# Conditioned top-2 mixture of experts with a shared expert

A Trainium2 kernel in raw Bass, and a series of changes to it. Each change is traced through the code, then its result is given.

The kernel gathers one conditioning matrix per batch entry, spreads them into the block-diagonal `cond_diag`, and multiplies the tokens by it on the tensor engine. Scores from a gate pick two of eight experts per token; Pool ranks the experts and gathers their rows into slots, and accumulating DMAs add the weighted results into `out`, while a shared expert serves all tokens. Each fp32 product with `w1` or `w2` is three matmuls on high and low parts: ACT or Pool makes the high part, the vector engine subtracts it to make the low part. SP streams weights into single raw buffers (`w1_raw`, `w2_raw`), which are split into pairs of buffers chosen by parity. The engines are ordered by hand-counted semaphores: an engine waits for a cumulative count that a named number of earlier instructions must have raised.

## The inputs

The reference program's inputs, by name, type and shape:

~~~text
x: float32 [32, 32, 256]
itok_B_1_198: int32 [32]
L0_cond_weights: float32 [200, 32, 32]
L0_ffn_gate_w: float32 [256, 8]
L0_ffn_w1: float32 [8, 256, 1024]
L0_ffn_b1: float32 [8, 1024]
L0_ffn_w2: float32 [8, 1024, 256]
L0_ffn_b2: float32 [8, 256]
L0_ffn_wd: float32 [8, 256, 32]
L0_ffn_wu: float32 [8, 32, 256]
L0_ffn_sw1: float32 [256, 1024]
L0_ffn_sb1: float32 [1024]
L0_ffn_sw2: float32 [1024, 256]
L0_ffn_sb2: float32 [256]
L0_ffn_swd: float32 [256, 32]
L0_ffn_swu: float32 [32, 256]
~~~

## The kernel

This version passes the check below. Parts that the changes do not touch are left out, as marked.

~~~python
from contextlib import ExitStack
import concourse.bass as bass
from concourse import mybir
F32 = mybir.dt.float32
F32R = mybir.dt.float32r
BF16 = mybir.dt.bfloat16
I32 = mybir.dt.int32
U32 = mybir.dt.uint32
ALU = mybir.AluOpType
ACT = mybir.ActivationFunctionType
AX_X = mybir.AxisListType.X
P = 128
B, C, D = 32, 32, 256
T = B * C
NT = T // P
SPT = P // C
E, K = 8, 2
H = 4 * D
RANK = 32
CAP = int(T * 1.25 / E)
SLOTS = K * CAP
SHARED_SCALE = 0.2
KD = D // P
NF = H // P
HT = NF + 1
HALF = T // 2
HTILES = HALF // P
QUARTER = HALF // 2
QTILES = QUARTER // P
EARLY = HTILES + QTILES
LAST = E + 2
ROW = D + 4
VALUES = 5
ST = (SLOTS + P - 1) // P
ST_ROWS = [min(P, SLOTS - s * P) for s in range(ST)]
LEAST = K * T // E
TILES = [ST] * (E - 1) + [LEAST // P]
SCATTERS = sum(TILES)
CHUNKS = 4
LATE_LO = 1
FC = H // CHUNKS
FT = NF // CHUNKS
FEW = 2 * P + P // 4
STEP = P // 8
COUNT_AT = 4
MAP_AT = 2
TOKENS_AFTER = (3, 4, 5, 6)
ROWS_FROM = E // 2
STEPS_AT = (2, 4)
SIZES = [FEW - STEP * sum(r >= s for s in STEPS_AT) for r in range(E)]
WARM_UP = 6
ON_DVE, ON_ACT, ON_POOL = ((1, 0), (1, 1)), ((0, 3), (0, 2), (1, 3)), ((0, 1), (0, 0), (1, 2))
OUT_OF_REACH = -1.0e30
PAST_END = float(1 << 20)
N_BIAS1, N_SBIAS1 = E * NF, NF
N_BIAS = N_BIAS1 + N_SBIAS1
LOW = 3 * RANK
LOW_GATE = LOW + 2 * E
def build(nc, x, itok, cond_w, gate_w, w1, b1, w2, b2, wd, wu, sw1, sb1, sw2, sb2, swd, swu, out, slot_rows, cond_rows):
    with ExitStack() as ctx:
        def sb(name, shape, dt=F32):
            return ctx.enter_context(nc.sbuf_tensor(name, shape, dt))
        def bank(name):
            return ctx.enter_context(nc.psum_tensor(name, [P, 512], F32))
        def sem(name):
            return ctx.enter_context(nc.semaphore(name))
# ... lines 67 to 171 left out
        x_rows_out = [sem(f"x_rows_out{h}") for h in range(2)]
        spare_out = sem("spare_out")
        base_out = sem("base_out")
        combined = sem("combined")
        consts = sem("consts")
        ident_made = sem("ident_made")
        empty_made = sem("empty_made")
        diag_zero = sem("diag_zero")
        cond_turned = sem("cond_turned")
        diag_dve = sem("diag_dve")
        diag_act = sem("diag_act")
        diag_pool = sem("diag_pool")
        xct_made = sem("xct_made")
        xct_hi = sem("xct_hi")
        xct_lo = sem("xct_lo")
        xct_kept = sem("xct_kept")
        rows_made = sem("rows_made")
        rows_copied = sem("rows_copied")
        rows_zero = sem("rows_zero")
# ... lines 191 to 245 left out
        swd_v = swd.rearrange("(k p) r -> p k r", p=P)
        sw2_v = sw2.rearrange("(t p) f -> p t f", p=P)
        x_rows = slot_rows.rearrange("a b -> (a b)")[0:T * D].rearrange("(t f) -> t f", f=D)
        x_rows_v = x_rows.rearrange("(t p) f -> p t f", p=P)
        w1_v = w1.rearrange("e (k p) f -> e p k f", p=P)
        w2_v = w2.rearrange("e (t p) f -> e p t f", p=P)
        wd_v = wd.rearrange("e (k p) r -> e p k r", p=P)
        def hid_count(u, j):
            return u * HT + (j + 1) - (1 if u == LAST else 0)
        def diag_part(half, g):
            d = slice(half * (C // 2), (half + 1) * (C // 2))
            return cond_diag[g * C:(g + 1) * C, :, g * C + d.start:g * C + d.stop], diag_v[:, g, :, d]
        def hid_before(v):
            return v * HT
        def wd_pair(v, par):
            if v > 0:
                return wd_h[par][:, :, :, :], wd_l[par][:, :, :, :]
            return [w[:, :, 0:LOW].rearrange("p k (g r) -> p k g r", g=3) for w in (low_gate_h, low_gate_l)]
        def made_count(u, j):
            if u == 1 and j == 0:
                return 2
            return hid_count(u, j) + (1 if u == 0 and j > 0 else 0)
        def hid_banks(u):
            if u == 0:
                six = [hid_ps[2], y_ps[1], y_ps[0], hid_ps[0], hid_ps[1], turn_ps[1]]
                return six + six[:HT - len(six)]
            if u == 1:
                return [row_ps] + [hid_ps[j % 3] for j in range(1, HT)]
            return turn_ps + hid_ps + turn_ps[:1] + hid_ps
        def hid_bank(u, j):
            return hid_banks(u)[j]
        def held_by(u, j):
            tiles = [i for i in range(1 if u == LAST else 0, j) if hid_banks(u)[i] is hid_banks(u)[j]]
            return tiles[-1] if tiles else None
        token_bank = [hid_bank(0, j) for j in TOKENS_AFTER]
        rows_bank = [y_ps[0], y_ps[1], row_ps]
        def rows_tiles(e):
            return [ST - 1] * (TILES[e] == ST) + list(range(ST - 1))
        TURNED_AT = 2
        def y_before(v):
            return EARLY + sum(KD if e < ROWS_FROM else TILES[e] for e in range(v - 2))
        block = ctx.enter_context(nc.Block())
        @block.sync
        def _(sp):
            at_rank = {}
            def load_first(v):
# ... lines 292 to 299 left out
                for g in range(3):
                    sp.dma_start(wu_raw[g * RANK:(g + 1) * RANK, :], wu[e] if v <= E else swu).then_inc(wu_in, 16)
                sp.dma_start(wu_raw[LOW:LOW + 2, :],
                             (b2[e] if v <= E else sb2).partition_broadcast(2)).then_inc(wu_in, 16)
                sp.wait_ge(w1_lo, v * CHUNKS)
                sp.dma_start(w1_raw[:, :, :], w1_v[e] if v <= E else sw1_v).then_inc(w1_in, 16)
            def load_second(v):
                sp.wait_ge(w2_lo, v * CHUNKS)
                sp.dma_start(w2_raw[:, :, :], w2_v[at_rank[v]] if v <= E else sw2_v).then_inc(w2_in, 16)
            sp.dma_start(itok_col[:, :], itok.rearrange("(b a) -> b a", a=1)).then_inc(itok_in, 16)
            sp.dma_start(x_in[:, 0:HTILES, :], x_v[:, 0:HTILES, :]).then_inc(x_loaded[0], 16)
            sp.dma_start(gate_raw[:, :, :], gate_w.rearrange("(k p) e -> p k e", p=P)).then_inc(gate_in, 16)
            sp.dma_start(wd_raw[:, :, :], swd_v).then_inc(wd_in, 16)
            sp.wait_ge(cond_in, 16)
            sp.dma_start(x_in[:, HTILES:NT, :], x_v[:, HTILES:NT, :]).then_inc(x_loaded[1], 16)
            sp.dma_start(w1_raw[:, :, 0:H // 2], sw1_v[:, :, 0:H // 2]).then_inc(w1_in, 16)
            sp.dma_start(w1_raw[:, :, H // 2:H], sw1_v[:, :, H // 2:H]).then_inc(w1b_in, 16)
            sp.dma_start(w2_raw[:, :, :], sw2_v).then_inc(w2_in, 16)
            for g in range(3):
                sp.dma_start(wu_raw[g * RANK:(g + 1) * RANK, :], swu).then_inc(wu_in, 16)
            sp.wait_ge(rows_zero, 1)
            sp.dma_start(wu_raw[LOW:LOW + 2, :], sb2.partition_broadcast(2)).then_inc(wu_in, 16)
            for h in range(2):
                sp.wait_ge(rows_copied, (h + 1) * NT // 4)
                half = slice(h * HTILES, (h + 1) * HTILES)
                sp.dma_start(x_rows_v[:, half, :], token_row[:, half, :]).then_inc(x_rows_out[h], 16)
            load_first(1)
            load_second(1)
# ... lines 328 to 348 left out
        def _(pool):
            pool.memset(ident[:, :], 0.0).then_inc(ident_made, 1)
            pool.wait_ge(ident_made, 1)
            pool.affine_select(out=ident[:, :], in_=ident[:, :], compare_op=ALU.not_equal, fill=1.0, base=0,
                               pattern=[[-1, P]], channel_multiplier=1).then_inc(ident_made, 1)
            pool.memset(ones[:, :], 1.0).then_inc(consts, 1)
            pool.wait_ge(itok_in, 16)
            pool.indirect_dma_start(
                out=cond_g[:, :], out_offset=None, in_=cond_v,
                in_offset=bass.IndirectOffsetOnAxis(ap=itok_col[:, 0:1].bitcast(U32), axis=0)).then_inc(cond_in, 16)
            pool.memset(empty_row[:, :], 0.0).then_inc(empty_made, 1)
            pool.iota(rank_of[:, :, :], pattern=[[0, NT], [-1, E]], base=E, channel_multiplier=0,
                      allow_small_or_imprecise_dtypes=True).then_inc(consts, 1)
            pool.wait_ge(consts, 2)
            pool.affine_select(out=before[:, :], in_=ones[:, :], compare_op=ALU.is_gt, fill=0.0, base=0,
                               pattern=[[1, P]], channel_multiplier=-1).then_inc(consts, 1)
            pool.iota(place_number[:, :], pattern=[[1, P]], base=0, channel_multiplier=0,
                      allow_small_or_imprecise_dtypes=True).then_inc(consts, 1)
            pool.iota(tile_number[:, :, :, :], pattern=[[0, NT], [0, K], [1, ST]], base=0, channel_multiplier=0,
                      allow_small_or_imprecise_dtypes=True).then_inc(consts, 1)
            pool.iota(spare_row[:, :, :], pattern=[[0, E], [P, ST]], base=T + 1, channel_multiplier=1,
                      allow_small_or_imprecise_dtypes=True).then_inc(consts, 1)
            pool.iota(values[:, :, :, 0], pattern=[[0, NT], [0, K]], base=1, channel_multiplier=1,
                      allow_small_or_imprecise_dtypes=True).then_inc(consts, 1)
            pool.iota(values[:, :, :, 1], pattern=[[1, NT], [0, K]], base=0, channel_multiplier=0,
                      allow_small_or_imprecise_dtypes=True).then_inc(consts, 1)
            for i in range(2):
                pool.memset(slot_in[i][:, ST - 1, :], 0.0).then_inc(consts, 1)
            pool.iota(row_of[:, :, :], pattern=[[1, E], [0, E]], base=0, channel_multiplier=0,
                      allow_small_or_imprecise_dtypes=True).then_inc(consts, 1)
            pool.iota(col_of[:, :, :], pattern=[[0, E], [1, E]], base=0, channel_multiplier=0,
                      allow_small_or_imprecise_dtypes=True).then_inc(consts, 1)
            def wd_hi_part(v, par):
                if v >= 2:
                    pool.wait_ge(hid_made, hid_before(v))
                pool.wait_ge(wd_in, 16 * (v + 1))
                pool.tensor_copy(wd_pair(v, par)[0], wd_raw[:, :, :].unsqueeze(2).to_broadcast(
                    [P, KD, 3, RANK])).then_inc(wd_hi, 1)
            def wu_hi_part(v, par):
                if v >= 2:
                    pool.wait_ge(y_made, y_before(v))
                pool.wait_ge(wu_in, 64 * (v + 1))
                pool.tensor_copy(wu_s[par][:, :], wu_raw[:, :]).then_inc(wu_hi, 1)
            def gather(e, par):
                if e >= 2:
                    pool.wait_ge(slots_turned, (e - 1) * KD)
                for s in range(TILES[e]):
                    n = ST_ROWS[s]
                    pool.indirect_dma_start(
                        out=slot_in[par][0:n, s, :], out_offset=None, in_=x_rows,
                        in_offset=bass.IndirectOffsetOnAxis(ap=slot_src[0:n, e, s:s + 1].bitcast(U32),
                                                            axis=0)).then_inc(slots_in[par], 16)
            def combine(e, par):
                pool.wait_ge(y_weighted, e * ST + 1)
                if e > 0:
                    pool.wait_ge(combined, e * (16 * ST))
                for i, s in enumerate(rows_tiles(e) if e >= ROWS_FROM else range(ST)):
                    n = ST_ROWS[s]
                    if i > 0:
                        pool.wait_ge(y_weighted, e * ST + i + 1)
                    pool.indirect_dma_start(
                        out=out, out_offset=bass.IndirectOffsetOnAxis(ap=slot_tok[0:n, e, s:s + 1].bitcast(U32), axis=0),
                        in_=y_row[0:n, s, :], in_offset=None,
                        compute_op=ALU.add).then_inc(combined, 16)
            wd_hi_part(0, 0)
            pool.wait_ge(wd_hi, 1)
            pool.wait_ge(diag_zero, 1)
            for i, (half, g) in enumerate(ON_POOL):
                pool.wait_ge(cond_turned, half + 1)
                pool.tensor_copy(*diag_part(half, g)).then_inc(diag_pool, 1)
                pool.wait_ge(diag_pool, i + 1)
            pool.wait_ge(w2_in, 16)
            for c in range(CHUNKS):
                pool.tensor_copy(w2_h[0][:, c * FT:(c + 1) * FT, :],
                                 w2_raw[:, c * FT:(c + 1) * FT, :]).then_inc(w2_hi, 1)
            wu_hi_part(0, 0)
            ranks = [0]
            def rank(ins):
                ranks[0] += 1
                ins.then_inc(ranking, 1)
                pool.wait_ge(ranking, ranks[0])
            def rank_experts():
                pool.wait_ge(used_copied, 1)
                pool.wait_ge(consts, 12)
                rank(pool.tensor_scalar(count16[:, :, :], used_raw[:, :, :], float(CAP), float(E), ALU.min, ALU.mult))
                rank(pool.tensor_tensor(tie[:, :], count16[:, 0, :], count16[:, 1, :], ALU.add))
# ... lines 435 to 461 left out
            def period(e, par):
                if e + 2 < E:
                    gather(e + 2, par)
                if e + 2 <= E:
                    wd_hi_part(e + 2, par)
                wu_hi_part(e + 2, par)
                if e == 1:
                    pool.wait_ge(base_out, 48)
                    pool.wait_ge(spare_out, 16)
                if e > 0:
                    combine(e - 1, 1 - par)
# ... lines 473 to 476 left out
        def _(act):
# ... lines 478 to 480 left out
            def w1_chunk(v, par, c):
                if c == 0:
                    act.wait_ge(w1_in, 16 * (v + 1))
                act.activation(w1_h[par][:, :, c * FC:(c + 1) * FC], w1_raw[:, :, c * FC:(c + 1) * FC],
                               ACT.Copy).then_inc(w1_hi, 1)
            def w2_chunk(v, par, c):
                if c == 0:
                    act.wait_ge(w2_in, 16 * (v + 1))
                    if v >= 2:
                        act.wait_ge(y_made, y_before(v))
                act.activation(w2_h[par][:, c * FT:(c + 1) * FT, :], w2_raw[:, c * FT:(c + 1) * FT, :],
                               ACT.Copy).then_inc(w2_hi, 1)
            act.wait_ge(warm_set, 1)
            act.activation(warm_act[:, :], warm_act[:, :], ACT.Gelu)
            act.wait_ge(gate_in, 16)
            act.activation(low_gate_h[:, :, LOW:LOW + E], gate_raw[:, :, :], ACT.Copy).then_inc(gate_hi, 1)
            act.wait_ge(diag_zero, 1)
            for half, g in ON_ACT:
                act.wait_ge(cond_turned, half + 1)
                act.activation(*diag_part(half, g), ACT.Copy).then_inc(diag_act, 1)
            act.wait_ge(bias_turned, 1)
            act.activation(bias_t[:, :], row_ps[:, 0:N_BIAS], ACT.Copy).then_inc(bias_ready, 1)
            def xct_hi_half(h):
                for k in range(KD):
                    act.wait_ge(xct_made, h * KD + k + 1)
                    src = hid_ps[k] if h == 0 else turn_ps[k]
                    act.activation(xct_h[:, k, h * HALF:(h + 1) * HALF], src[:, :], ACT.Copy).then_inc(xct_hi, 1)
            def copy_rows(b):
                act.wait_ge(rows_made, b + 1)
                act.activation(token_row[:, 2 * b:2 * b + 2, :],
                               token_bank[b][:, :].rearrange("p (t f) -> p t f", t=2), ACT.Copy).then_inc(rows_copied, 1)
            def keep_xct(h):
                for k in range(KD):
                    act.wait_ge(xct_lo, h * KD + k + 1)
                    src = hid_ps[k] if h == 0 else turn_ps[k]
                    act.activation(xct_f[:, k, h * HALF:(h + 1) * HALF], src[:, :], ACT.Copy).then_inc(xct_kept, 1)
            xct_hi_half(0)
            xct_hi_half(1)
# ... lines 519 to 521 left out
            def gelu_tile(u, j, n, bias):
                act.wait_ge(hid_made, made_count(u, j))
                if u == 1 and j == 0:
                    act.wait_ge(y_made, HTILES)
                if u == 0 and j < 3:
                    pass
                else:
                    act.wait_ge(hid_split, hid_count(u, j) - 3)
                src = hid_bank(u, j)
                if j == 0:
                    act.activation(gelu_f[2 * RANK:3 * RANK, 0, 0:n], src[2 * RANK:3 * RANK, 0:n], ACT.Gelu)
                    act.activation(low_s[0:LOW, 0:n], src[0:LOW, 0:n], ACT.Gelu).then_inc(hid_gelu, 1)
                else:
                    act.activation(gelu_f[:, j % 3, 0:n], src[:, 0:n], ACT.Gelu, bias=bias(j - 1))
                    act.activation(hid_h[:, j - 1, 0:n], src[:, 0:n], ACT.Gelu, bias=bias(j - 1)).then_inc(hid_gelu, 1)
            def slots_hi_part():
                for k in range(KD):
                    act.activation(xs_h[:, k, :], turn_ps[k][:, 0:SLOTS], ACT.Copy).then_inc(slots_hi, 1)
            shared_bias = lambda f: bias_t[:, N_BIAS1 + f:N_BIAS1 + f + 1]
            for j in range(HT):
# ... lines 542 to 547 left out
                if j == COUNT_AT:
                    act.wait_ge(pos_made, 1)
                    act.activation(used_raw[:, :, :], turn_ps[0][:, NT * K * E:(NT + 1) * K * E].rearrange(
                        "p (k e) -> p k e", k=K), ACT.Copy).then_inc(used_copied, 1)
            for b in range(NT // 2):
                copy_rows(b)
            act.wait_ge(centred, 1)
            act.activation(expd[:, :, :], expd[:, :, :], ACT.Exp).then_inc(expd_made, 1)
            act.activation(warm_act[:, :], warm_act[:, :], ACT.Gelu)
            last_cols = slice(QUARTER, 2 * QUARTER)
            act.wait_ge(rows_made, NT // 2)
            act.activation(base[2 * RANK:LOW, NT - 1, :], row_ps[2 * RANK:LOW, last_cols], ACT.Gelu)
            act.activation(low_last[0:LOW, :], row_ps[0:LOW, last_cols], ACT.Gelu).then_inc(low_last_gelu, 1)
            for j in range(HT):
                gelu_tile(1, j, QUARTER, shared_bias)
            for c in range(CHUNKS):
                w1_chunk(1, 1, c)
            for c in range(CHUNKS):
                w2_chunk(1, 1, c)
                if c == 0:
                    act.wait_ge(slots_turned, KD)
                    slots_hi_part()
            act.wait_ge(bias_sorted, 1)
            def period(e, par):
                for j in range(HT):
                    gelu_tile(e + 2, j, SLOTS, lambda f: bias_s[:, e, f:f + 1])
                for c in range(CHUNKS):
                    w1_chunk(e + 2, par, c)
                    if c == 1 and e < E - 1:
                        act.wait_ge(slots_turned, e * KD + 2 * KD)
                        slots_hi_part()
                for c in range(CHUNKS):
                    w2_chunk(e + 2, par, c)
                for m in range(KD if e < ROWS_FROM else 0):
                    act.wait_ge(y_made, y_before(e + 2) + (m + 1))
                    act.activation(y_t[:, m, :], y_ps[m][:, 0:SLOTS], ACT.Copy).then_inc(y_copied, 1)
            for e in range(E):
                period(e, e % 2)
# ... lines 586 to 588 left out
        def _(dve):
            dve.memset(warm_act[:, :], 0.0).then_inc(warm_set, 1)
            dve.memset(wu_raw[LOW:P, :], 0.0).then_inc(rows_zero, 1)
            dve.memset(cond_diag[:, :, :], 0.0).then_inc(diag_zero, 1)
            dve.memset(less_high[:, :], 0.0)
            dve.memset(low_s[LOW:P, :].bitcast(F32), 0.0).then_inc(low_ready, 1)
            dve.wait_ge(low_ready, 1)
            dve.memset(less_high[RANK:2 * RANK, :], -1.0)
            dve.memset(less_high[LOW:LOW + 1, :], -1.0)
            dve.memset(low_s[LOW:LOW + 2, :].bitcast(F32), 1.0).then_inc(low_ready, 1)
            def w1_chunk(c, par, v):
                dve.wait_ge(w1_hi, v * CHUNKS + c + 1)
                cols = slice(c * FC, (c + 1) * FC)
                dve.tensor_tensor(w1_l[par][:, :, cols], w1_raw[:, :, cols], w1_h[par][:, :, cols].bitcast(F32),
                                  ALU.subtract).then_inc(w1_lo, 1)
            def w2_chunk(c, par, v):
                dve.wait_ge(w2_hi, v * CHUNKS + c + 1)
                rows = slice(c * FT, (c + 1) * FT)
                dve.tensor_tensor(w2_l[par][:, rows, :], w2_raw[:, rows, :], w2_h[par][:, rows, :].bitcast(F32),
                                  ALU.subtract).then_inc(w2_lo, 1)
            def wd_part(par, v):
                dve.wait_ge(wd_hi, v + 1)
                hi, lo = wd_pair(v, par)
                dve.tensor_tensor(lo, wd_raw[:, :, :].unsqueeze(2).to_broadcast([P, KD, 3, RANK]), hi.bitcast(F32),
                                  ALU.subtract).then_inc(wd_lo, 1)
            def wu_part(par, v):
                dve.wait_ge(wu_hi, v + 1)
                dve.wait_ge(low_ready, 2)
                dve.scalar_tensor_tensor(out=wu_s[par][:, :], in0=wu_s[par][:, :].bitcast(F32), scalar=less_high[:, 0:1],
                                         in1=wu_raw[:, :], op0=ALU.mult, op1=ALU.add).then_inc(wu_lo, 1)
            def split_tile(u, j, n):
                dve.wait_ge(hid_gelu, hid_count(u, j))
                if j == 0:
                    lo = slice(2 * RANK, 3 * RANK)
                    dve.tensor_tensor(low_s[lo, 0:n], gelu_f[lo, 0, 0:n], low_s[lo, 0:n].bitcast(F32),
                                      ALU.subtract).then_inc(hid_split, 1)
                else:
                    dve.tensor_tensor(hid_l[:, j - 1, 0:n], gelu_f[:, j % 3, 0:n], hid_h[:, j - 1, 0:n].bitcast(F32),
                                      ALU.subtract).then_inc(hid_split, 1)
            dve.wait_ge(cond_in, 16)
            for half in range(2):
                d = slice(half * (C // 2), (half + 1) * (C // 2))
                dve.transpose(cond_t[:, d.start * B:d.stop * B], cond_dc[:, d, :]).then_inc(cond_turned, 1)
            dve.wait_ge(cond_turned, 2)
            for half, g in ON_DVE:
                dve.tensor_copy(*diag_part(half, g)).then_inc(diag_dve, 1)
            dve.wait_ge(gate_in, 16)
            dve.wait_ge(gate_hi, 1)
            dve.memset(low_gate_l[:, :, LOW:LOW_GATE].bitcast(F32), 0.0)
            dve.tensor_tensor(low_gate_h[:, :, LOW + E:LOW_GATE], gate_raw[:, :, :],
                              low_gate_h[:, :, LOW:LOW + E].bitcast(F32), ALU.subtract).then_inc(gate_lo, 1)
            wd_part(0, 0)
            def xct_lo_half(h):
                for k in range(KD):
                    dve.wait_ge(xct_hi, h * KD + k + 1)
                    src = hid_ps[k] if h == 0 else turn_ps[k]
                    cols = slice(h * HALF, (h + 1) * HALF)
                    dve.tensor_tensor(xct_l[:, k, cols], src[:, :], xct_h[:, k, cols].bitcast(F32),
                                      ALU.subtract).then_inc(xct_lo, 1)
            def copy_scores(h):
                dve.wait_ge(hid_made, made_count(h, 0))
                dve.tensor_copy(scores[:, h * HALF:(h + 1) * HALF], hid_bank(h, 0)[LOW:LOW_GATE, :]).then_inc(scores_copied, 1)
            xct_lo_half(0)
            xct_lo_half(1)
            w1_chunk(0, 0, 0)
            copy_scores(0)
            copy_scores(1)
            w1_chunk(1, 0, 0)
            split_tile(0, 0, HALF)
            steps = [0]
            def step(ins):
                steps[0] += 1
                ins.then_inc(route, 1)
                dve.wait_ge(route, steps[0])
            def over_e(ap):
                return ap.unsqueeze(2).to_broadcast([P, NT, E])
            dve.wait_ge(logits_made, 1)
            step(dve.tensor_reduce(logits[:, :, :], turn_ps[0][:, 0:NT * 2 * E].rearrange(
                "p (t part e) -> p t e part", t=NT, part=2), AX_X, ALU.add))
            def choose(k):
                scores_k = logits if k == 0 else second
                if k == 0:
                    dve.wait_ge(consts, 12)
                else:
                    step(dve.scalar_tensor_tensor(out=second[:, :, :], in0=chosen[:, :, 0, :], scalar=OUT_OF_REACH,
                                                  in1=logits[:, :, :], op0=ALU.mult, op1=ALU.add))
                step(dve.tensor_reduce(top[k][:, :], scores_k[:, :, :], AX_X, ALU.max))
                step(dve.tensor_tensor(is_top[:, :, :], scores_k[:, :, :], over_e(top[k][:, :]), ALU.is_equal))
                step(dve.tensor_tensor(is_top[:, :, :], is_top[:, :, :], rank_of[:, :, :], ALU.mult))
                step(dve.tensor_reduce(best[:, :], is_top[:, :, :], AX_X, ALU.max))
                step(dve.tensor_tensor(chosen[:, :, k, :], rank_of[:, :, :], over_e(best[:, :]), ALU.is_equal))
            def centre():
                dve.tensor_tensor(expd[:, :, 0:E], logits[:, :, :], over_e(top[0][:, :]), ALU.subtract)
                dve.tensor_tensor(expd[:, :, E], top[1][:, :], top[0][:, :], ALU.subtract).then_inc(centred, 1)
            def make_values():
                dve.wait_ge(expd_made, 1)
                step(dve.tensor_reduce(denom[:, :], expd[:, :, 0:E], AX_X, ALU.add))
                step(dve.reciprocal(weight[:, :, 0], denom[:, :]))
                step(dve.tensor_tensor(weight[:, :, 1], expd[:, :, E], weight[:, :, 0], ALU.mult))
                step(dve.tensor_copy(values[:, :, :, 2], weight[:, :, :]))
                step(dve.tensor_tensor(weight_rest[:, :, :], weight[:, :, :], values[:, :, :, 2], ALU.subtract))
                step(dve.tensor_copy(values[:, :, :, 3], weight_rest[:, :, :]))
                step(dve.tensor_tensor(values[:, :, :, 4], weight_rest[:, :, :], values[:, :, :, 3], ALU.subtract))
# ... lines 692 to 710 left out
            def compare_places(k):
                dve.tensor_tensor(at_place[:, :, k, :], place_of[:, :, k:k + 1].to_broadcast([P, NT, P]),
                                  place_number[:, :].unsqueeze(1).to_broadcast([P, NT, P]),
                                  ALU.is_equal).then_inc(at_place_made, 1)
# ... lines 715 to 739 left out
            def pick_biases():
                dve.tensor_tensor(picks, bias_t[:, 0:N_BIAS1].rearrange("p (e f) -> p f e", e=E).unsqueeze(1).to_broadcast(
                    [P, E, NF, E]), has_rank[:, :, :].unsqueeze(2).to_broadcast([P, E, NF, E]), ALU.mult).then_inc(bias_picked, 1)
            def sort_biases():
                dve.wait_ge(bias_picked, 1)
                dve.tensor_reduce(bias_s[:, :, :], picks, AX_X, ALU.add).then_inc(bias_sorted, 1)
            def side_data():
                dve.wait_ge(map_made, 1)
                turned = turn_ps[1][:, 0:VALUES * E * ST].rearrange("p (v e s) -> p v e s", v=VALUES, e=E)
                dve.tensor_copy(token_at[:, :, :], turned[:, 0, :, :]).then_inc(side_math, 1)
                dve.tensor_copy(slot_w[:, :, :], turned[:, 2, :, :]).then_inc(side_math, 1)
                dve.wait_ge(side_math, 2)
                dve.scalar_tensor_tensor(out=token_at[:, :, :], in0=turned[:, 1, :, :], scalar=float(P),
                                         in1=token_at[:, :, :], op0=ALU.mult, op1=ALU.add).then_inc(side_math, 1)
                dve.tensor_tensor(slot_w[:, :, :], slot_w[:, :, :], turned[:, 3, :, :], ALU.add).then_inc(side_math, 1)
                dve.wait_ge(side_math, 4)
                dve.tensor_scalar(slot_src[:, :, :], token_at[:, :, :], -1.0, 0.0, ALU.add, ALU.max).then_inc(sources_known, 1)
                dve.tensor_scalar(slot_free[:, :, :], token_at[:, :, :], 0.0, None, ALU.is_equal).then_inc(side_math, 1)
                dve.tensor_tensor(slot_w[:, :, :], slot_w[:, :, :], turned[:, 4, :, :], ALU.add)
                dve.wait_ge(side_math, 5)
                dve.tensor_tensor(slot_row[:, :, :], slot_free[:, :, :], spare_row[:, :, :], ALU.mult).then_inc(side_math, 1)
                dve.wait_ge(side_math, 6)
                dve.scalar_tensor_tensor(out=slot_tok[:, :, :], in0=token_at[:, :, :], scalar=-1.0, in1=slot_row[:, :, :],
                                         op0=ALU.add, op1=ALU.add).then_inc(slots_sided, 1)
            def shared_row(t):
                dve.wait_ge(y_made, t + 1)
                dve.scalar_tensor_tensor(out=base[:, t, :], in0=y_ps[t % 2][:, 0:D], scalar=SHARED_SCALE,
                                         in1=x_in[:, t, :], op0=ALU.mult, op1=ALU.add).then_inc(base_done, 1)
            def slots_lo_part(e):
                for k in range(KD):
                    dve.wait_ge(slots_hi, e * KD + (k + 1))
                    dve.tensor_tensor(xs_l[:, k, :], turn_ps[k][:, 0:SLOTS], xs_h[:, k, :].bitcast(F32),
                                      ALU.subtract).then_inc(slots_lo, 1)
            def weigh_rows(e, par):
                if e > 0:
                    dve.wait_ge(combined, e * (16 * ST))
                dve.wait_ge(slots_sided, 1)
                for s in range(ST):
                    n = ST_ROWS[s]
                    dve.wait_ge(y_turned, e * ST + (1 if s == 0 else ST))
                    src = y_ps[0][0:n, 0:D] if s == 0 else row_ps[0:n, (s - 1) * D:s * D]
                    dve.tensor_scalar(y_row[0:n, s, :], src, slot_w[0:n, e, s:s + 1], None,
                                      ALU.mult).then_inc(y_weighted, 1)
            def weigh_made(e):
                dve.wait_ge(combined, e * (16 * ST))
                dve.wait_ge(slots_sided, 1)
                for i, s in enumerate(rows_tiles(e)):
                    n = ST_ROWS[s]
                    dve.wait_ge(y_made, y_before(e + 2) + (i + 1))
                    dve.tensor_scalar(y_row[0:n, s, :], rows_bank[s][0:n, 0:D], slot_w[0:n, e, s:s + 1], None,
                                      ALU.mult).then_inc(y_weighted, 1)
# ... lines 791 to 813 left out
            key_tokens()
            make_values()
            value_tokens()
            shared_row(2)
            shared_row(3)
            for j in range(HT):
                split_tile(1, j, QUARTER)
                if j == MAP_AT:
                    side_data()
                    pick_biases()
                if j == MAP_AT + 1:
                    sort_biases()
                if j == MAP_AT + 2:
                    wd_part(1, 1)
                    wu_part(1, 1)
            for c in range(CHUNKS):
                w1_chunk(c, 1, 1)
            w2_chunk(0, 1, 1)
            shared_row(HTILES)
            slots_lo_part(0)
            w2_chunk(1, 1, 1)
            shared_row(HTILES + 1)
            def low_of_last():
                dve.wait_ge(low_last_gelu, 1)
                lo = slice(2 * RANK, LOW)
                dve.tensor_tensor(low_last[lo, :], base[lo, NT - 1, :], low_last[lo, :].bitcast(F32),
                                  ALU.subtract).then_inc(low_last_made, 1)
                dve.memset(low_last[LOW:P, :].bitcast(F32), 0.0).then_inc(low_ready, 1)
                dve.wait_ge(low_ready, 3)
                dve.memset(low_last[LOW:LOW + 2, :].bitcast(F32), 1.0).then_inc(low_last_made, 1)
            def period(e, par, rows=True):
                for j in range(HT):
                    split_tile(e + 2, j, SLOTS)
                    if e == 0 and 1 <= j < CHUNKS - 1:
                        w2_chunk(j + 1, 1, 1)
                    if e == 1 and j == HT - 1:
                        low_of_last()
                    if rows and j == 3:
                        if e - 1 < ROWS_FROM:
                            weigh_rows(e - 1, 1 - par)
                        else:
                            weigh_made(e - 1)
                    if rows and 2 <= j < LATE_LO + 2:
                        w2_chunk(CHUNKS - LATE_LO - 2 + j, 1 - par, e + 1)
                for c in range(CHUNKS):
                    w1_chunk(c, par, e + 2)
                    if c == 1:
                        if e + 2 <= E:
                            wd_part(par, e + 2)
                        wu_part(par, e + 2)
                        if e < E - 1:
                            slots_lo_part(e + 1)
                for c in range(CHUNKS - LATE_LO):
                    w2_chunk(c, par, e + 2)
# ... lines 868 to 870 left out
            def last_row(t):
                dve.wait_ge(y_made, y_before(LAST) + (t - EARLY + 1))
                dve.wait_ge(sums_back, 16)
                dve.scalar_tensor_tensor(out=base[:, t, :], in0=y_ps[t % 2][:, 0:D], scalar=SHARED_SCALE,
                                         in1=base[:, t, :], op0=ALU.mult, op1=ALU.add).then_inc(base_done, 1)
            weigh_made(E - 1)
            for j in range(1, HT):
# ... lines 878 to 881 left out
                last_row(t)
        @block.tensor
        def _(pe):
            def three(out_ap, l_h, l_l, r_h, r_l, start, stop):
                pe.matmul(out_ap, l_h, r_h, start=start, stop=False)
                pe.matmul(out_ap, l_h, r_l, start=False, stop=False)
                return pe.matmul(out_ap, l_l, r_h, start=False, stop=stop)
            pe.wait_ge(consts, 1)
            with pe.Fori(0, WARM_UP) as _:
                for _ in range(16):
                    pe.matmul(y_ps[0][:, 0:P], ones[:, :], ones[:, :], start=True, stop=True)
            pe.wait_ge(ident_made, 2)
            pe.wait_ge(biases_in, 32)
            pe.transpose(row_ps[:, 0:N_BIAS], bias_rows[0:N_BIAS, :], ident[0:N_BIAS, 0:N_BIAS]).then_inc(bias_turned, 1)
            for h in range(2):
                pe.wait_ge(diag_dve, len(ON_DVE))
                pe.wait_ge(diag_act, len(ON_ACT))
                pe.wait_ge(diag_pool, len(ON_POOL))
                pe.wait_ge(x_loaded[h], 16)
                for k in range(KD):
                    dst = hid_ps[k] if h == 0 else turn_ps[k]
                    for t in range(HTILES):
                        ins = pe.matmul(dst[:, t * P:(t + 1) * P], x_in[:, h * HTILES + t, k * P:(k + 1) * P],
                                        cond_diag[:, h * HTILES + t, :], start=True, stop=True)
                    ins.then_inc(xct_made, 1)
            def make_rows(b):
                pe.wait_ge(xct_kept, 2 * KD)
                pe.wait_ge(hid_gelu, hid_count(0, TOKENS_AFTER[b]))
                for t in (2 * b, 2 * b + 1):
                    for k in range(KD):
                        ins = pe.transpose(token_bank[b][:, (t % 2) * D + k * P:(t % 2) * D + (k + 1) * P],
                                           xct_f[:, k, t * P:(t + 1) * P], ident[:, :])
                ins.then_inc(rows_made, 1)
            def gate_tokens():
                pe.wait_ge(scores_copied, 2)
                pe.wait_ge(xct_kept, 1)
                for t in range(NT):
                    ins = pe.transpose(turn_ps[0][:, t * 2 * E:(t + 1) * 2 * E], scores[:, t * P:(t + 1) * P],
                                       ident[0:2 * E, 0:2 * E])
                ins.then_inc(logits_made, 1)
            pe.wait_ge(bias_ready, 1)
            def count_before():
                pe.wait_ge(chosen_made, 1)
                flat = chosen[:, :, :, :].rearrange("p t k e -> p (t k e)")
                w = K * E
                for s in range(NT, 0, -1):
                    pe.matmul(turn_ps[0][:, s * w:(NT + 1) * w], ones[:, :], flat[:, 0:(NT + 1 - s) * w],
                              start=(s == NT), stop=False, skip_group_check=True)
                ins = pe.matmul(turn_ps[0][:, 0:NT * w], before[:, :], flat, start=False, stop=True,
                                skip_group_check=True)
                ins.then_inc(pos_made, 1)
            def hidden(u, j, par, v, x_h, x_l, cols, n):
                if j > 0 and (j - 1) % FT == 0:
                    pe.wait_ge(w1_lo, v * CHUNKS + ((j - 1) // FT + 1))
                if j == 0:
                    pe.wait_ge(wd_lo, v + 1)
                if u < 2 and j == 0:
                    pe.wait_ge(gate_lo, 1)
                    pe.wait_ge(xct_lo, (u + 1) * KD)
                elif held_by(u, j) is not None:
                    pe.wait_ge(hid_gelu, hid_count(u, held_by(u, j)))
                elif u == 1:
                    pe.wait_ge(hid_gelu, hid_count(0, HT - 1))
                m = P if j > 0 else LOW if u > 1 else LOW_GATE
                dst = hid_bank(u, j)[0:m, 0:n]
# ... lines 947 to 955 left out
            def shared_out(h, t):
                n = h * HTILES + t
                if t == 0:
                    pe.wait_ge(wu_lo, 1)
                    pe.wait_ge(hid_split, h * HT + 1)
                if n >= 2:
                    pe.wait_ge(base_done, n - 1)
# ... lines 963 to 1043 left out
            def map_slots():
                pe.wait_ge(keyed_made, K)
                for k in range(K):
                    pe.wait_ge(at_place_made, k + 1)
                    for t in range(NT):
                        ins = pe.matmul(turn_ps[1][:, 0:VALUES * E * ST], at_place[:, t, k, :],
                                        key_values[k][:, t, :, :].rearrange("p v g -> p (v g)"),
                                        start=(k == 0 and t == 0), stop=(k == K - 1 and t == NT - 1))
                ins.then_inc(map_made, 1)
# ... lines 1053 to 1116 left out
_INS = ["x", "itok_B_1_198", "L0_cond_weights", "L0_ffn_gate_w", "L0_ffn_w1", "L0_ffn_b1", "L0_ffn_w2", "L0_ffn_b2",
        "L0_ffn_wd", "L0_ffn_wu", "L0_ffn_sw1", "L0_ffn_sb1", "L0_ffn_sw2", "L0_ffn_sb2", "L0_ffn_swd", "L0_ffn_swu"]
def kernel(**inputs):
# ... lines 1120 to 1124 left out
    for name in _INS:
        a = np.ascontiguousarray(inputs[name])
        arrays[f"in_{name}"] = a
        args.append(nc.dram_tensor(f"in_{name}", a.shape, mybir.dt.from_np(a.dtype), kind="ExternalInput").ap())
    out = nc.dram_tensor("out_rows", (T + SLOTS, D), F32, kind="ExternalOutput").ap()
    slot_rows = nc.dram_tensor("slot_rows", (E * SLOTS, ROW), F32, kind="Internal").ap()
    cond_rows = nc.dram_tensor("cond_rows", (B, C * C), F32, kind="Internal").ap()
# ... lines 1132 to 1135 left out
~~~

## The check

Each version is built for the chip and then run in the instruction-level simulator with its race detector on. The run must end, and the outputs must be finite and agree with the reference within bounds. A version can fail by a data race (a PSUM bank conflict among them), a semaphore race, a deadlock, NaN or inf, wrong values, a read of memory that it has not written, or a refusal by the build. The simulator fills memory that was never written with NaN and refuses most reads of bytes that still belong to an earlier tile.

## Change 1, to the kernel above

~~~diff
--- before.py
+++ after.py
@@ -48,8 +48,10 @@
 ROWS_FROM = E // 2
 STEPS_AT = (2, 4)
 SIZES = [FEW - STEP * sum(r >= s for s in STEPS_AT) for r in range(E)]
-WARM_UP = 6
-ON_DVE, ON_ACT, ON_POOL = ((1, 0), (1, 1)), ((0, 3), (0, 2), (1, 3)), ((0, 1), (0, 0), (1, 2))
+WARM_UP = 4
+WARM_ON = 8
+TURN_D = C // 2
+ON_ACT, ON_POOL = (3, 2), (1, 0)
 OUT_OF_REACH = -1.0e30
 PAST_END = float(1 << 20)
 N_BIAS1, N_SBIAS1 = E * NF, NF
@@ -178,6 +180,7 @@
         empty_made = sem("empty_made")
         diag_zero = sem("diag_zero")
         cond_turned = sem("cond_turned")
+        cond_spread = sem("cond_spread")
         diag_dve = sem("diag_dve")
         diag_act = sem("diag_act")
         diag_pool = sem("diag_pool")
@@ -252,9 +255,8 @@
         wd_v = wd.rearrange("e (k p) r -> e p k r", p=P)
         def hid_count(u, j):
             return u * HT + (j + 1) - (1 if u == LAST else 0)
-        def diag_part(half, g):
-            d = slice(half * (C // 2), (half + 1) * (C // 2))
-            return cond_diag[g * C:(g + 1) * C, :, g * C + d.start:g * C + d.stop], diag_v[:, g, :, d]
+        def diag_part(g):
+            return cond_diag[g * C:(g + 1) * C, :, g * C:g * C + TURN_D], diag_v[:, g, :, 0:TURN_D]
         def hid_before(v):
             return v * HT
         def wd_pair(v, par):
@@ -413,10 +415,9 @@
             wd_hi_part(0, 0)
             pool.wait_ge(wd_hi, 1)
             pool.wait_ge(diag_zero, 1)
-            for i, (half, g) in enumerate(ON_POOL):
-                pool.wait_ge(cond_turned, half + 1)
-                pool.tensor_copy(*diag_part(half, g)).then_inc(diag_pool, 1)
-                pool.wait_ge(diag_pool, i + 1)
+            pool.wait_ge(cond_turned, 1)
+            for g in ON_POOL:
+                pool.tensor_copy(*diag_part(g)).then_inc(diag_pool, 1)
             pool.wait_ge(w2_in, 16)
             for c in range(CHUNKS):
                 pool.tensor_copy(w2_h[0][:, c * FT:(c + 1) * FT, :],
@@ -495,9 +496,9 @@
             act.wait_ge(gate_in, 16)
             act.activation(low_gate_h[:, :, LOW:LOW + E], gate_raw[:, :, :], ACT.Copy).then_inc(gate_hi, 1)
             act.wait_ge(diag_zero, 1)
-            for half, g in ON_ACT:
-                act.wait_ge(cond_turned, half + 1)
-                act.activation(*diag_part(half, g), ACT.Copy).then_inc(diag_act, 1)
+            act.wait_ge(cond_turned, 1)
+            for g in ON_ACT:
+                act.activation(*diag_part(g), ACT.Copy).then_inc(diag_act, 1)
             act.wait_ge(bias_turned, 1)
             act.activation(bias_t[:, :], row_ps[:, 0:N_BIAS], ACT.Copy).then_inc(bias_ready, 1)
             def xct_hi_half(h):
@@ -626,12 +627,12 @@
                     dve.tensor_tensor(hid_l[:, j - 1, 0:n], gelu_f[:, j % 3, 0:n], hid_h[:, j - 1, 0:n].bitcast(F32),
                                       ALU.subtract).then_inc(hid_split, 1)
             dve.wait_ge(cond_in, 16)
-            for half in range(2):
-                d = slice(half * (C // 2), (half + 1) * (C // 2))
-                dve.transpose(cond_t[:, d.start * B:d.stop * B], cond_dc[:, d, :]).then_inc(cond_turned, 1)
-            dve.wait_ge(cond_turned, 2)
-            for half, g in ON_DVE:
-                dve.tensor_copy(*diag_part(half, g)).then_inc(diag_dve, 1)
+            dve.transpose(cond_t[:, 0:TURN_D * B], cond_dc[:, 0:TURN_D, :]).then_inc(cond_turned, 1)
+            dve.wait_ge(cond_spread, 1)
+            spread = y_ps[1][0:C, :].rearrange("c (d t g) -> c g t d", t=NT, g=SPT)
+            for g in range(SPT):
+                dve.tensor_copy(cond_diag[g * C:(g + 1) * C, :, g * C + TURN_D:(g + 1) * C],
+                                spread[:, g, :, :]).then_inc(diag_dve, 1)
             dve.wait_ge(gate_in, 16)
             dve.wait_ge(gate_hi, 1)
             dve.memset(low_gate_l[:, :, LOW:LOW_GATE].bitcast(F32), 0.0)
@@ -888,13 +889,19 @@
                 return pe.matmul(out_ap, l_l, r_h, start=False, stop=stop)
             pe.wait_ge(consts, 1)
             with pe.Fori(0, WARM_UP) as _:
-                for _ in range(16):
+                for _ in range(10):
                     pe.matmul(y_ps[0][:, 0:P], ones[:, :], ones[:, :], start=True, stop=True)
             pe.wait_ge(ident_made, 2)
+            pe.wait_ge(cond_in, 16)
+            for d in range(TURN_D, C):
+                ins = pe.transpose(y_ps[1][0:C, (d - TURN_D) * B:(d - TURN_D + 1) * B], cond_dc[:, d, :], ident[0:B, 0:B])
+            ins.then_inc(cond_spread, 1)
             pe.wait_ge(biases_in, 32)
             pe.transpose(row_ps[:, 0:N_BIAS], bias_rows[0:N_BIAS, :], ident[0:N_BIAS, 0:N_BIAS]).then_inc(bias_turned, 1)
+            for _ in range(WARM_ON):
+                pe.matmul(y_ps[0][:, 0:P], ones[:, :], ones[:, :], start=True, stop=True)
             for h in range(2):
-                pe.wait_ge(diag_dve, len(ON_DVE))
+                pe.wait_ge(diag_dve, SPT)
                 pe.wait_ge(diag_act, len(ON_ACT))
                 pe.wait_ge(diag_pool, len(ON_POOL))
                 pe.wait_ge(x_loaded[h], 16)
~~~

The change fills the second half of each `cond_diag` block from tensor-engine transposes through `y_ps[1]`, redistributes the first-half copies, and reshapes the warm-up. Two things are to be checked: whether both halves of every group in `cond_diag` are written before `diag_dve`, `diag_act` and `diag_pool` release the tensor engine, and whether `spread` matches the order written into `y_ps[1]` and is read before that bank's reuse.

`SPT` is 4. ACT copies the first halves of groups 3 and 2, Pool those of groups 1 and 0, and the vector engine all four second halves. The tensor engine waits for 4, 2 and 2, so all eight pieces are in. Transpose `d` fills 32 columns from `(d - TURN_D) * B`, and column b = t * 4 + g is the order `(d t g)`. The four `diag_dve` increments hold back the next use of `y_ps[1]`; `WARM_ON` writes `y_ps[0]`.

On Pool, `diag_v[:, g, ...]` lies in partitions 0-31 for every group, but group 1 goes to partitions 32-63. Core 0 therefore writes 32-47, which core 2 owns. The diff drops `pool.wait_ge(diag_pool, i + 1)`, and `pool.wait_ge(w2_in, 16)` counts only a DMA. The Trainium skill, "GPSIMD Engine Reference", says a core starts its next instruction without waiting for the others. Core 2 has no share in these 32-partition copies, so it can write `w2_h[0]` in partitions 32-47 while core 0 still writes `cond_diag` there.

Verdict: it fails with a data race.

Result: the version failed with a data race.

~~~text
RaceCondition: Serialization hazard (Pool instruction with Q7 core 0 writing SBUF partitions 32-47 then Pool instruction with Q7 core 2 writing SBUF partitions 32-47): the earlier instruction is Pool instruction #23 and engine Pool is only synchronized with Pool instructions through #22 when the current instruction issues; two Q7 cores both reading, or both writing, the same 16 SBUF partitions at the same time can corrupt data and hang the Pool engine (seen on trn2 hardware). Make the Pool engine wait for the earlier instruction's completion before it issues the current one.
Earlier instruction:
I-382 :  PL TensorCopy wait:S[cond_turned]>=1 out=[dt.float32@cond_diag_set+32800:[[1024, 32], [128, 8], [1, 16]]] in=[dt.float32@gelu_f_set+1:[[1536, 32], [4, 8], [32, 16]]]  update:S[diag_pool]++1
Current instruction:
[cut]
~~~

## Change 2, to the kernel above

~~~diff
--- before.py
+++ after.py
@@ -48,8 +48,10 @@
 ROWS_FROM = E // 2
 STEPS_AT = (2, 4)
 SIZES = [FEW - STEP * sum(r >= s for s in STEPS_AT) for r in range(E)]
-WARM_UP = 6
-ON_DVE, ON_ACT, ON_POOL = ((1, 0), (1, 1)), ((0, 3), (0, 2), (1, 3)), ((0, 1), (0, 0), (1, 2))
+WARM_UP = 4
+WARM_ON = 8
+TURN_D = C // 2
+ON_DVE, ON_ACT, ON_POOL = (1,), (3, 2), (0,)
 OUT_OF_REACH = -1.0e30
 PAST_END = float(1 << 20)
 N_BIAS1, N_SBIAS1 = E * NF, NF
@@ -178,6 +180,7 @@
         empty_made = sem("empty_made")
         diag_zero = sem("diag_zero")
         cond_turned = sem("cond_turned")
+        cond_spread = sem("cond_spread")
         diag_dve = sem("diag_dve")
         diag_act = sem("diag_act")
         diag_pool = sem("diag_pool")
@@ -252,9 +255,8 @@
         wd_v = wd.rearrange("e (k p) r -> e p k r", p=P)
         def hid_count(u, j):
             return u * HT + (j + 1) - (1 if u == LAST else 0)
-        def diag_part(half, g):
-            d = slice(half * (C // 2), (half + 1) * (C // 2))
-            return cond_diag[g * C:(g + 1) * C, :, g * C + d.start:g * C + d.stop], diag_v[:, g, :, d]
+        def diag_part(g):
+            return cond_diag[g * C:(g + 1) * C, :, g * C:g * C + TURN_D], diag_v[:, g, :, 0:TURN_D]
         def hid_before(v):
             return v * HT
         def wd_pair(v, par):
@@ -413,9 +415,9 @@
             wd_hi_part(0, 0)
             pool.wait_ge(wd_hi, 1)
             pool.wait_ge(diag_zero, 1)
-            for i, (half, g) in enumerate(ON_POOL):
-                pool.wait_ge(cond_turned, half + 1)
-                pool.tensor_copy(*diag_part(half, g)).then_inc(diag_pool, 1)
+            pool.wait_ge(cond_turned, 1)
+            for i, g in enumerate(ON_POOL):
+                pool.tensor_copy(*diag_part(g)).then_inc(diag_pool, 1)
                 pool.wait_ge(diag_pool, i + 1)
             pool.wait_ge(w2_in, 16)
             for c in range(CHUNKS):
@@ -495,9 +497,9 @@
             act.wait_ge(gate_in, 16)
             act.activation(low_gate_h[:, :, LOW:LOW + E], gate_raw[:, :, :], ACT.Copy).then_inc(gate_hi, 1)
             act.wait_ge(diag_zero, 1)
-            for half, g in ON_ACT:
-                act.wait_ge(cond_turned, half + 1)
-                act.activation(*diag_part(half, g), ACT.Copy).then_inc(diag_act, 1)
+            act.wait_ge(cond_turned, 1)
+            for g in ON_ACT:
+                act.activation(*diag_part(g), ACT.Copy).then_inc(diag_act, 1)
             act.wait_ge(bias_turned, 1)
             act.activation(bias_t[:, :], row_ps[:, 0:N_BIAS], ACT.Copy).then_inc(bias_ready, 1)
             def xct_hi_half(h):
@@ -626,12 +628,12 @@
                     dve.tensor_tensor(hid_l[:, j - 1, 0:n], gelu_f[:, j % 3, 0:n], hid_h[:, j - 1, 0:n].bitcast(F32),
                                       ALU.subtract).then_inc(hid_split, 1)
             dve.wait_ge(cond_in, 16)
-            for half in range(2):
-                d = slice(half * (C // 2), (half + 1) * (C // 2))
-                dve.transpose(cond_t[:, d.start * B:d.stop * B], cond_dc[:, d, :]).then_inc(cond_turned, 1)
-            dve.wait_ge(cond_turned, 2)
-            for half, g in ON_DVE:
-                dve.tensor_copy(*diag_part(half, g)).then_inc(diag_dve, 1)
+            dve.transpose(cond_t[:, 0:TURN_D * B], cond_dc[:, 0:TURN_D, :]).then_inc(cond_turned, 1)
+            dve.wait_ge(cond_spread, 1)
+            spread = y_ps[1][0:C, :].rearrange("c (d t g) -> c g t d", t=NT, g=SPT)
+            for g in range(SPT):
+                dve.tensor_copy(cond_diag[g * C:(g + 1) * C, :, g * C + TURN_D:(g + 1) * C],
+                                spread[:, g, :, :]).then_inc(diag_dve, 1)
             dve.wait_ge(gate_in, 16)
             dve.wait_ge(gate_hi, 1)
             dve.memset(low_gate_l[:, :, LOW:LOW_GATE].bitcast(F32), 0.0)
@@ -888,13 +890,19 @@
                 return pe.matmul(out_ap, l_l, r_h, start=False, stop=stop)
             pe.wait_ge(consts, 1)
             with pe.Fori(0, WARM_UP) as _:
-                for _ in range(16):
+                for _ in range(10):
                     pe.matmul(y_ps[0][:, 0:P], ones[:, :], ones[:, :], start=True, stop=True)
             pe.wait_ge(ident_made, 2)
+            pe.wait_ge(cond_in, 16)
+            for d in range(TURN_D, C):
+                ins = pe.transpose(y_ps[1][0:C, (d - TURN_D) * B:(d - TURN_D + 1) * B], cond_dc[:, d, :], ident[0:B, 0:B])
+            ins.then_inc(cond_spread, 1)
             pe.wait_ge(biases_in, 32)
             pe.transpose(row_ps[:, 0:N_BIAS], bias_rows[0:N_BIAS, :], ident[0:N_BIAS, 0:N_BIAS]).then_inc(bias_turned, 1)
+            for _ in range(WARM_ON):
+                pe.matmul(y_ps[0][:, 0:P], ones[:, :], ones[:, :], start=True, stop=True)
             for h in range(2):
-                pe.wait_ge(diag_dve, len(ON_DVE))
+                pe.wait_ge(diag_dve, SPT)
                 pe.wait_ge(diag_act, len(ON_ACT))
                 pe.wait_ge(diag_pool, len(ON_POOL))
                 pe.wait_ge(x_loaded[h], 16)
~~~

The change routes the second half of each `cond_diag` block through tensor-engine transposes into `y_ps[1]`, reassigns the first-half copies through new `ON_DVE`, `ON_ACT` and `ON_POOL` tuples, and reshapes the warm-up. Two things are to be checked: whether `spread` reads `y_ps[1]` in the order the transposes wrote it, and whether every group has a `diag_part` copy issued for its first half.

Transpose `d`, for d from 16 to 31, writes columns `(d - TURN_D) * B` onward of `y_ps[1]`, with one column per b. With `NT` = 8 and `SPT` = 4, b is t * 4 + g, so the bank reads as `(d t g)`, and `spread[:, g, :, :]` is t by d, the shape of its destination. `cond_spread` is raised by the last transpose, and the tensor engine waits for four `diag_dve` before it uses that bank again. The second halves are right.

First halves come from `diag_part(g)`. ACT loops over `ON_ACT` = (3, 2) and Pool over `ON_POOL` = (0,). `ON_DVE` = (1,) is defined, but the vector loop that used it now copies `spread`, so group 1 gets no `diag_part` copy.

The waits are 4, 2 and 1, and all are met, so nothing stalls. Partitions 32-63, columns 32-47 of every `cond_diag` tile keep the zeros of the `diag_zero` memset. Tokens with b % 4 = 1 and d below 16, 128 of 1024, get a zero product in place of their conditioned row, and the outputs are finite but wrong.

Verdict: it gives wrong values.

Result: the version gave wrong values.

~~~text
output 0 (32, 32, 256): relative error 1.846e-01 (under 2e-2 is asked for); farthest at (21, 14, 23): 0.7571449279785156 for 3.5828042030334473
~~~

## Change 3, to the kernel above

~~~diff
--- before.py
+++ after.py
@@ -48,7 +48,7 @@
 ROWS_FROM = E // 2
 STEPS_AT = (2, 4)
 SIZES = [FEW - STEP * sum(r >= s for s in STEPS_AT) for r in range(E)]
-WARM_UP = 6
+WARM_UP = 5
 ON_DVE, ON_ACT, ON_POOL = ((1, 0), (1, 1)), ((0, 3), (0, 2), (1, 3)), ((0, 1), (0, 0), (1, 2))
 OUT_OF_REACH = -1.0e30
 PAST_END = float(1 << 20)
@@ -820,19 +820,22 @@
                 split_tile(1, j, QUARTER)
                 if j == MAP_AT:
                     side_data()
-                    pick_biases()
-                if j == MAP_AT + 1:
-                    sort_biases()
                 if j == MAP_AT + 2:
                     wd_part(1, 1)
                     wu_part(1, 1)
+                if j == MAP_AT + 3:
+                    pick_biases()
+                if j == MAP_AT + 5:
+                    sort_biases()
             for c in range(CHUNKS):
                 w1_chunk(c, 1, 1)
             w2_chunk(0, 1, 1)
             shared_row(HTILES)
             slots_lo_part(0)
+            shared_row(HTILES + 1)
             w2_chunk(1, 1, 1)
-            shared_row(HTILES + 1)
+            w2_chunk(2, 1, 1)
+            w2_chunk(3, 1, 1)
             def low_of_last():
                 dve.wait_ge(low_last_gelu, 1)
                 lo = slice(2 * RANK, LOW)
@@ -888,7 +891,7 @@
                 return pe.matmul(out_ap, l_l, r_h, start=False, stop=stop)
             pe.wait_ge(consts, 1)
             with pe.Fori(0, WARM_UP) as _:
-                for _ in range(16):
+                for _ in range(15):
                     pe.matmul(y_ps[0][:, 0:P], ones[:, :], ones[:, :], start=True, stop=True)
             pe.wait_ge(ident_made, 2)
             pe.wait_ge(biases_in, 32)
~~~

The change moves `pick_biases` and `sort_biases` to later tiles, calls `shared_row(HTILES + 1)` earlier, adds two `w2_chunk` calls before the periods, and shortens the warm-up. Two things are to be checked: whether `picks` and `bias_t` are free and intact at the later tiles, and whether each chunk of `w2_l` is made exactly once per load, so that `w2_lo` counts correctly.

`HT` is 9, so `pick_biases` now runs at j = 5 and `sort_biases` at j = 7, still joined by `bias_picked`. `bias_t` is filled by the ACT copy that raises `bias_ready`, ahead of the tiles, and ACT still waits for `bias_sorted` before its periods. The move is not what decides.

`CHUNKS` is 4. Before the periods the vector engine now makes chunks 0, 1, 2 and 3 for v = 1. Four increments belong to v = 0, the count that `load_second(1)` waits for, so `w2_lo` now stands at 8 there. But `period` still holds `w2_chunk(j + 1, 1, 1)` for e = 0 and j = 1, 2, which makes chunks 2 and 3 a second time.

`load_second(2)` waits for `w2_lo` at 2 * 4 = 8, so SP may start the third load of `w2_raw`, the one that takes `w2_in` to 48. The repeated chunk 2 waits only for `w2_hi` at 7, long satisfied, and reads rows 4 and 5 of `w2_raw`. Nothing orders that read against the DMA overwriting them.

Verdict: it fails with a data race.

Result: the version failed with a data race.

~~~text
RaceCondition: Single-core race (core 0)
READ(w2_raw) without proper synchronization with prior op WRITE(w2_raw) that updates w2_in to 48, but this READ only waited on w2_in >= 32. The prior op is SDMA packets on HWDGE queue of SP (qSPDynamicHW) engines 0,1,2,3,4,5,6,7,8,9,10,11,12,13,14,15 (#30 on engine 0).
Prior Instruction I-140 :  SP DMACopy wait:S[w2_lo]>=8 out=[dt.float32@w2_raw_set:[[2048, 128], [256, 8], [1, 256]], R64[SP_bcreg0_lo:SP_bcreg0_hi]] in=[dt.float32@in_L0_ffn_w2_set:R[SP_tmp_136][[256, 128], [32768, 8], [1, 256]], R64[SP_bcreg0_lo:SP_bcreg0_hi]] queue=qSPDynamicHW mode=Copy oob_is_err=True cce_op=AluOpType.bypass single_packet=False ant_dge_precooked=True  update:S[w2_in]+=16
[cut]
~~~

## Change 4, to the kernel above

~~~diff
--- before.py
+++ after.py
@@ -554,10 +554,6 @@
             act.wait_ge(centred, 1)
             act.activation(expd[:, :, :], expd[:, :, :], ACT.Exp).then_inc(expd_made, 1)
             act.activation(warm_act[:, :], warm_act[:, :], ACT.Gelu)
-            last_cols = slice(QUARTER, 2 * QUARTER)
-            act.wait_ge(rows_made, NT // 2)
-            act.activation(base[2 * RANK:LOW, NT - 1, :], row_ps[2 * RANK:LOW, last_cols], ACT.Gelu)
-            act.activation(low_last[0:LOW, :], row_ps[0:LOW, last_cols], ACT.Gelu).then_inc(low_last_gelu, 1)
             for j in range(HT):
                 gelu_tile(1, j, QUARTER, shared_bias)
             for c in range(CHUNKS):
@@ -567,6 +563,10 @@
                 if c == 0:
                     act.wait_ge(slots_turned, KD)
                     slots_hi_part()
+            last_cols = slice(QUARTER, 2 * QUARTER)
+            act.wait_ge(map_made, 1)
+            act.activation(base[2 * RANK:LOW, NT - 1, :], row_ps[2 * RANK:LOW, last_cols], ACT.Gelu)
+            act.activation(low_last[0:LOW, :], row_ps[0:LOW, last_cols], ACT.Gelu).then_inc(low_last_gelu, 1)
             act.wait_ge(bias_sorted, 1)
             def period(e, par):
                 for j in range(HT):
@@ -668,7 +668,7 @@
             def choose(k):
                 scores_k = logits if k == 0 else second
                 if k == 0:
-                    dve.wait_ge(consts, 12)
+                    dve.wait_ge(consts, 11)
                 else:
                     step(dve.scalar_tensor_tensor(out=second[:, :, :], in0=chosen[:, :, 0, :], scalar=OUT_OF_REACH,
                                                   in1=logits[:, :, :], op0=ALU.mult, op1=ALU.add))
~~~

The change moves the two Gelu activations that fill `base` and `low_last` behind the `w2_chunk` calls and a wait on `map_made`, and lowers a vector-engine wait on `consts` to 11. Two things are to be checked: whether `last_cols` of `row_ps` stays unwritten until the moved reads without a circular wait, and whether 11 on `consts` covers every Pool-made constant that the vector engine reads.

ACT still runs `copy_rows(3)`, which waits for `rows_made` at 4 = `NT // 2`, ahead of the moved pair, so the dropped wait was already covered. `last_cols` is 256-511 of `row_ps`. Tile 0 of u = 1 fills the whole bank early: `copy_scores(1)` reads all 512 columns of it behind `hid_made` at 2, and `gelu_tile(1, 0)` reads columns 0-255. The next user of 256-511 is expert 0's third row tile, `row_ps[0:n, (s - 1) * D:s * D]`; that expert passes through `gelu_tile(2, ...)` and the `y_t` copies of `period(0)`, all behind the pair on ACT.

`gelu_tile(1, 8)` waits for `hid_split` at 18 - 3 = 15, which is `split_tile(1, 5)`. The vector engine passed `side_data`'s wait on `map_made` at j = 2, so the new wait is already met. `low_of_last` needs the pair only after tile 8 of the vector engine's `period(1)`. No circle forms.

Pool raises `consts` in order: `rank_of` 2, `before` 3, `place_number` 4, `tile_number` 5, `spare_row` 6, `values` 7 and 8, `slot_in` 9 and 10, `row_of` 11, `col_of` 12. The vector engine's reads of these in the printed lines end at 6, and Pool's `rank_experts` itself waits for 12.

Verdict: it passes the check.

Result: the version passed the check.

## Change 5, to the kernel above

~~~diff
--- before.py
+++ after.py
@@ -48,7 +48,7 @@
 ROWS_FROM = E // 2
 STEPS_AT = (2, 4)
 SIZES = [FEW - STEP * sum(r >= s for s in STEPS_AT) for r in range(E)]
-WARM_UP = 6
+WARM_UP = 5
 ON_DVE, ON_ACT, ON_POOL = ((1, 0), (1, 1)), ((0, 3), (0, 2), (1, 3)), ((0, 1), (0, 0), (1, 2))
 OUT_OF_REACH = -1.0e30
 PAST_END = float(1 << 20)
@@ -255,6 +255,9 @@
         def diag_part(half, g):
             d = slice(half * (C // 2), (half + 1) * (C // 2))
             return cond_diag[g * C:(g + 1) * C, :, g * C + d.start:g * C + d.stop], diag_v[:, g, :, d]
+        def xct_pieces(h, k):
+            pieces = 2 if (h, k) == (1, KD - 1) else 1
+            return [slice(i * HALF // pieces, (i + 1) * HALF // pieces) for i in range(pieces)]
         def hid_before(v):
             return v * HT
         def wd_pair(v, par):
@@ -504,7 +507,9 @@
                 for k in range(KD):
                     act.wait_ge(xct_made, h * KD + k + 1)
                     src = hid_ps[k] if h == 0 else turn_ps[k]
-                    act.activation(xct_h[:, k, h * HALF:(h + 1) * HALF], src[:, :], ACT.Copy).then_inc(xct_hi, 1)
+                    for c in xct_pieces(h, k):
+                        act.activation(xct_h[:, k, h * HALF + c.start:h * HALF + c.stop], src[:, c],
+                                       ACT.Copy).then_inc(xct_hi, 1)
             def copy_rows(b):
                 act.wait_ge(rows_made, b + 1)
                 act.activation(token_row[:, 2 * b:2 * b + 2, :],
@@ -640,11 +645,13 @@
             wd_part(0, 0)
             def xct_lo_half(h):
                 for k in range(KD):
-                    dve.wait_ge(xct_hi, h * KD + k + 1)
                     src = hid_ps[k] if h == 0 else turn_ps[k]
-                    cols = slice(h * HALF, (h + 1) * HALF)
-                    dve.tensor_tensor(xct_l[:, k, cols], src[:, :], xct_h[:, k, cols].bitcast(F32),
-                                      ALU.subtract).then_inc(xct_lo, 1)
+                    for i, c in enumerate(xct_pieces(h, k)):
+                        dve.wait_ge(xct_hi, h * KD + k + i + 1)
+                        cols = slice(h * HALF + c.start, h * HALF + c.stop)
+                        ins = dve.tensor_tensor(xct_l[:, k, cols], src[:, c], xct_h[:, k, cols].bitcast(F32),
+                                                ALU.subtract)
+                    ins.then_inc(xct_lo, 1)
             def copy_scores(h):
                 dve.wait_ge(hid_made, made_count(h, 0))
                 dve.tensor_copy(scores[:, h * HALF:(h + 1) * HALF], hid_bank(h, 0)[LOW:LOW_GATE, :]).then_inc(scores_copied, 1)
@@ -888,7 +895,7 @@
                 return pe.matmul(out_ap, l_l, r_h, start=False, stop=stop)
             pe.wait_ge(consts, 1)
             with pe.Fori(0, WARM_UP) as _:
-                for _ in range(16):
+                for _ in range(15):
                     pe.matmul(y_ps[0][:, 0:P], ones[:, :], ones[:, :], start=True, stop=True)
             pe.wait_ge(ident_made, 2)
             pe.wait_ge(biases_in, 32)
~~~

The change splits the last tile of the second half into two column pieces in both `xct_hi_half` and `xct_lo_half`, and shortens the warm-up. Two things are to be checked: whether the counts on `xct_hi` and `xct_lo` match what every waiter expects, and whether the scalar and vector engines may work on the two column pieces of `turn_ps[1]` at the same time.

`xct_hi_half` now raises `xct_hi` once for each of the tiles (0, 0), (0, 1) and (1, 0) and twice for (1, 1), five in all. `xct_lo_half` waits for 1, 2, 3, then 4 and 5, so each wait has its increment. `xct_lo` is raised after the inner loop, once per tile, and still reaches the 4 that `keep_xct(1)` and the tensor engine ask for. The counts agree.

The split tile is `turn_ps[1]`, 512 columns wide, and `bank` makes such a tensor as `[P, 512]` of F32: 512 * 4 bytes is 2 KiB, one whole bank on all 128 partitions. ACT reads columns 0-255 and raises `xct_hi` to 4, then reads columns 256-511 with no wait between. The vector engine's first piece waits for 4 only, and reads columns 0-255 while ACT's second read may be running.

The columns are disjoint, but the bank and the partitions are the same. The Trainium skill, "PSUM — Partial Sum Buffer", says that two engines on one bank and quadrant collide even when both only read: an error is raised and the reads can return wrong data. Count 4 does not order ACT's second read.

Verdict: it fails with a data race.

Result: the version failed with a data race.

~~~text
PsumBankConflict: PSUM bank conflict (core 0): DVE READ(turn_ps1) and the earlier Activation READ(turn_ps1) both use PSUM bank 6, partitions 0-31, and nothing orders them: the earlier instruction is Activation instruction #13 and engine DVE is only synchronized with Activation instructions through #12. Two engines may not access one 2048-byte PSUM bank within the same 32-partition quadrant at the same time, reads included and whether or not their bytes overlap (here partitions 0-127 on Activation and 0-127 on DVE): the bank is one single-ported RAM per partition and the hardware does not arbitrate. On trn2 the NEFF runs to completion and NRT reports TRAINIUM_NC_ERROR_TYPE_PSUM_COLLISION (NRT_EXEC_COMPLETED_WITH_ERR, code 1004), a colliding read can return corrupted data and a colliding Activation or DVE write is mostly dropped; measured for every pairing of a PE write, an Activation read or write and a DVE read or write in one block, clean across quadrants and across banks. Order the two with a semaphore wait, or put them on different banks. (neuron-cc's scheduler fences such pairs, in a pass concourse does not run; Tile serializes the accesses to each PSUM bank.)
[cut]
~~~
